# A change to a kernel

A Trainium2 kernel in raw Bass. Each change is traced through the code before it is run; then its result is given, and at the end why.

## The inputs

The reference program's inputs, by name, type and shape:

~~~text
x: float32 [16, 256, 128]
ctx_768: float32 [16, 64, 96]
L0_attn_Wq: float32 [128, 128]
L0_attn_bq: float32 [128]
L0_attn_Wk: float32 [128, 128]
L0_attn_bk: float32 [128]
L0_attn_Wv: float32 [128, 128]
L0_attn_bv: float32 [128]
L0_attn_Wo: float32 [128, 128]
L0_attn_bo: float32 [128]
L0_xattn_Wq: float32 [128, 128]
L0_xattn_bq: float32 [128]
L0_xattn_Wk: float32 [96, 128]
L0_xattn_bk: float32 [128]
L0_xattn_Wv: float32 [96, 128]
L0_xattn_bv: float32 [128]
L0_xattn_W1: float32 [128, 256]
L0_xattn_b1: float32 [256]
L0_xattn_W2: float32 [256, 128]
L0_xattn_b2: float32 [128]
L0_ffn_router_w: float32 [16, 128]
L0_ffn_gate_up_w: float32 [16, 128, 256]
L0_ffn_down_w: float32 [16, 128, 128]
L0_ffn_shared_gate_w: float32 [256, 128]
L0_ffn_shared_up_w: float32 [256, 128]
L0_ffn_shared_down_w: float32 [128, 256]
~~~

## The kernel

This version passes the check below. Parts that the changes do not touch are left out, as marked.

~~~python
import numpy as np
import concourse.bass as bass
from concourse import mybir
from contextlib import ExitStack
F32 = mybir.dt.float32
BF16 = mybir.dt.bfloat16
I32 = mybir.dt.int32
U32 = mybir.dt.uint32
ACT = mybir.ActivationFunctionType
ALU = mybir.AluOpType
AX = mybir.AxisListType
B, S, E = 16, 256, 128
M, EC = 64, 96
H, D = 16, 8
BLOCK, NGLOB = 64, 8
NB = S // BLOCK
PAIRS = H // 2
NT = B * S // 128
NE, TOPK, ED, SD = 16, 2, 128, 256
CAP = B * S + 128
# ... lines 21 to 27 stand in the diff
RUNS = [(GLOBALS[0], 1, 1, 0), (GLOBALS[1], GLOBALS[3] - GLOBALS[1], 4, 1), (GLOBALS[2], GLOBALS[4] - GLOBALS[2], 3, 5)]
G_ORDER = [a + s * i for a, s, c, _ in RUNS for i in range(c)]
assert sorted(G_ORDER) == GLOBALS
Q_PART = (0, 0, 0, 1, 1, 2)
K_PART = (0, 1, 2, 0, 1, 0)
NP = len(Q_PART)
# ... lines 34 to 36 left out
def constant_columns():
    p = np.arange(128)
    c = {}
    c["ident"] = np.eye(128)
# ... lines 41 to 51 left out
    c["experts"] = np.concatenate([np.tile(e, (128, 1)), np.tile(e * CAP, (128, 1)), p[:, None]], axis=1)
    c["ahead"] = np.concatenate([(p[:, None] < p[None, :]), np.ones((128, 128))], axis=1)
    return c
def shape_constants():
    p, t, k = np.arange(128)[:, None, None], np.arange(NT)[None, :, None], np.arange(TOPK)[None, None, :]
    row_of = ((t * 128 + p) * TOPK + k).reshape(128, NT * TOPK)
    return {"constants": np.concatenate(list(constant_columns().values()), axis=1).astype(np.float32),
            "row_of": np.concatenate([row_of, ROWS + 128 * np.arange(2 * NE)[None, :] + np.arange(128)[:, None]], axis=1).astype(np.int32)}
def at_least(eng, sem, value):
    if not isinstance(value, int) or value > 0:
        eng.wait_ge(sem, value)
def decoder(nc, t, out, phases="ABC"):
    ctx = ExitStack()
    with ctx:
        def sb(name, shape, dt=F32):
            return ctx.enter_context(nc.sbuf_tensor(name, shape, dt))
# ... lines 68 to 78 left out
        e_ = Sems("expert_")
        h_ = Sems("shared_")
        g_ = Sems("gather_")
        X = sb("x_rows", [128, NT, E])
        constants = sb("constants", list(t["constants"].shape))
        held, at = {}, 0
# ... lines 85 to 87 left out
        ident, same_head, outside, head_of_row = (held[n] for n in ("ident", "same_head", "outside", "head_of_row"))
# ... lines 89 to 106 left out
        wgu = sb("wgu", [E, NE, 2 * ED])
# ... lines 108 to 148 left out
        wd = kbd[0][:, :, :, :, :].rearrange("p j n a k -> p (j n a k)").bitcast(F32).rearrange("p (e c) -> p e c", c=E)
        zero_rows = sb("zero_rows", [128, 2 * NE - 1 + SLOT])
        row_of = sb("row_of", list(t["row_of"].shape), I32)
        st3, mv3 = sb("st3", [128, 2, 6]), sb("mv3", [128, 2, 2])
        veps3, rstd3 = sb("veps3", [128, 2]), sb("rstd3", [128, 2])
        xn3 = [sb(f"xn3_{i}", [128, 2, TOPK, SLOT]) for i in range(2)]
# ... lines 155 to 158 left out
        topf = sb("topf", [128, 2, TOPK])
        onehot = sb("onehot", [128, NT, TOPK, NE])
        topv = sb("topv", [128, NT, TOPK])
# ... lines 162 to 164 left out
        slots = sb("slots", [128, 2 * TOPK])
        picked = sb("picked", [128, 2, TOPK, NE])
        sloti = [sb(f"sloti{i}", [128, 2 * TOPK], I32) for i in range(2)]
        used = [sb(f"used{i}", [128, NE]) for i in range(2)]
        plan = sb("plan", [128, 6, NE])
        plani = sb("plani", [128, 2, NE], I32)
        tile_of = sb("tile_of", [128, 4])
        tails = sb("tails", [1, NE], I32)
# ... lines 173 to 194 stand in the diff
        ys = nc.dram_tensor("expert_out", (ROWS + 2 * NE * 128, E), F32, kind="Internal").ap()
        def loop2(eng, body, n):
            for k in (0, 1):
                body(k, 0, k)
            with eng.Fori(1, n // 2 - 1) as i:
                for k in (0, 1):
                    body(2 * i + k, i, k)
            for k in (0, 1):
# ... lines 203 to 226 stand in the diff
            with eng.Fori(alone // 2, B // 2 - 1) as i:
                body(2 * i, 0, True, True)
                body(2 * i + 1, 1, True, True)
            body(B - 2, 0, True, False)
            body(B - 1, 1, False, False)
        def numbers(eng, where, most):
            return nc.values_load_multi_w_load_instructions(where, engines=[eng.engine], min_val=0, max_val=most,
                                                            skip_runtime_bounds_check_because="the plan keeps them in range")[1]
        CROSS = "B" in phases
        def routed(b):
            return "C" in phases and (not isinstance(b, int) or 0 <= b < B)
        def wait_apart(eng, *waits):
            held = [(sem, v if isinstance(v, int) else eng.to_reg(v)) for sem, v in waits]
            eng.wait_ge(w_("began"), 1)
            for sem, v in held:
                at_least(eng, sem, v)
# ... lines 243 to 245 left out
        def _(sp):
            def load(dst, src, sem="weights", **how):
                sp.dma_start(dst, src, **how).then_inc(w_(sem), 16)
# ... lines 249 to 277 left out
            def regroup(s, b, p, keys):
                at = 0 if keys else S * p
                at_least(sp, s("pair"), 4 * (b - 1))
                for k in range(3):
                    sp.wait_ge(s("part"), 3 * b + k + 1)
                    for i in range(NP):
                        if Q_PART[i] == k:
                            sp.dma_start(qs[p][16 * i:16 * i + 16, :, :], part[:, k, at:at + S]).then_inc(s("got"), 16)
                        if keys and K_PART[i] == k:
                            sp.dma_start(kbd[p][16 * i:16 * i + 16].rearrange("r j n a k -> r j (n a k)"),
                                         part[:, k, S:3 * S]).then_inc(s("got"), 16)
                    if k == 0 and not keys:
                        sp.dma_start(ckbd[p][0:KROWS, :, :, :].rearrange("r j a k -> r j (a k)"),
                                     ck_scr[:, :, :, bass.ds(2 * M * b, 2 * M)].rearrange("i r j n -> (i r) j n")).then_inc(s("got"), 16)
                        at_least(sp, s("od"), b - 1)
                        sp.dma_start(cvbd[p][:, :, :], cvbd_all[:, bass.ds(b, 1), :, :].squeeze(1)).then_inc(s("got"), 16)
                wait_apart(sp, (s("got"), GOT[keys] * b + GOT[keys]))
            regroup(s_, 0, 0, True)
            sp.wait_ge(w_("ckpart"), 3)
            for i, k in enumerate(K_PART):
                sp.dma_start(ck_scr[i].rearrange("r j n -> (r j) n"), ckpart[:, k].rearrange("p b a k -> p (b a k)")).then_inc(w_("ck_put"), 16)
            sp.wait_ge(w_("ck_put"), 16 * NP)
            load(wgu[:, :, :], t["L0_ffn_gate_up_w"].rearrange("e c h -> c e h"), "experts")
            loop(sp, lambda b, p, one, two: one and regroup(s_, b + 1, 1 - p, True))
            if "B" in phases:
                sp.wait_ge(w_("cv"), 8)
                regroup(c_, 0, 0, False)
                sp.wait_ge(w_("set"), 5)
                for e in range(NE):
                    sp.dma_start(xs[NE * CAP + 128 * e:NE * CAP + 128 * (e + 1), :], zero_rows[:, NE + e:NE + e + SLOT]).then_inc(e_("zeros"), 16)
                sp.wait_ge(s_("pair"), 4 * B)
                load(wd, t["L0_ffn_down_w"].rearrange("e c h -> c e h"), "experts")
                loop(sp, lambda b, p, one, two: one and regroup(c_, b + 1, 1 - p, False))
            ov = out.rearrange("b (u p) c -> p (b u) c", p=128)
            if "C" not in phases:
                sp.wait_ge((c_ if "B" in phases else s_)("x_new"), B)
                sp.dma_start(ov, X[:, :, :]).then_inc(w_("stored"), 16)
                sp.wait_ge(w_("stored"), 16)
                return
            sp.wait_ge(r_("tails"), 1)
            with sp.Fori(0, NE // 4) as i:
                for q, end in enumerate(numbers(sp, tails[0:1, bass.ds(4 * i, 4)], NE * CAP - 128)):
                    sp.dma_start(xs[bass.ds(end, 128), :], zero_rows[:, bass.ds(4 * i + q, SLOT)]).then_inc(e_("zeros"), 16)
# ... lines 321 to 343 stand in the diff
        def _(pool):
            g = nc.gpsimd
            def rstd_of(s, b, mv=mv, veps=veps, rstd=rstd):
                wait_apart(pool, (s("aggr"), 2 * b + 2), (s("norm"), 2 * b))
                g.tensor_scalar(veps[:, :], mv[:, :, 1], EPS, None, ALU.add).then_inc(s("veps"), 1)
                pool.wait_ge(s("veps"), b + 1)
# ... lines 350 to 359 left out
            g.tensor_copy(identb[:, :], ident).then_inc(w_("ordered"), 1)
            g.memset(cvbd_all[:, :, :, :], 0.0).then_inc(w_("zeroed"), 1)
            g.memset(ck32, 0.0).then_inc(w_("zeroed"), 1)
            def add_bias(s, b, bias):
                pool.wait_ge(s("norm"), 2 * b + 2)
                g.tensor_tensor(X[:, bass.ds(2 * b, 2), :], X[:, bass.ds(2 * b, 2), :],
                                bias.unsqueeze(1).to_broadcast([128, 2, E]), ALU.add).then_inc(s("x_biased"), 1)
            def self_start(b, p):
                wait_apart(pool, (s_("xnT"), b + 1), (s_("vtok_ps"), b))
                for first, step, n, to in RUNS:
                    last = g.tensor_copy(xg[:, :, to:to + n],
                                         xnT[:, first:first + step * (n - 1) + 1:step].unsqueeze(1).to_broadcast([128, H, n]))
                last.then_inc(s_("xg"), 1)
                pool.wait_ge(s_("qk32"), 4 * b + 4)
                for dst, of in ((kg, k32), (qg, qkz)):
                    for first, step, n, to in RUNS:
                        src = of[p][:, first:first + step * (n - 1) + 1:step]
                        last = g.tensor_tensor(dst[p][:, :, to:to + n], src.unsqueeze(1).to_broadcast([128, H, n]),
                                               head_of_row[:, :].unsqueeze(2).to_broadcast([128, H, n]), ALU.mult)
                    last.then_inc(s_("kgqg"), 1)
            def self_body(b, p, one, two):
# ... lines 381 to 389 left out
                g.tensor_tensor(v, v, outside[:, :].unsqueeze(2).to_broadcast([128, NB, BLOCK]), ALU.mult).then_inc(s_("gmasked"), 1)
                wait_apart(pool, (s_("gq_rcp"), b + 1))
                g.tensor_scalar(pgq[:, :], pgq[:, :], gstat[:, 3:4], None, ALU.mult).then_inc(s_("gq_norm"), 1)
# ... lines 393 to 405 left out
            g.tensor_copy(zero_rows[:, E:E + 2 * NE].bitcast(I32), row_of[:, NT * TOPK:]).then_inc(w_("set"), 1)
# ... lines 407 to 413 left out
            if "B" in phases:
                def route_slots(b, p):
# ... lines 416 to 420 left out
                    for u in range(2):
                        g.tensor_tensor(picked[:, u, :, :], onehot[:, bass.ds(2 * b + u, 1), :, :].squeeze(1),
                                        rowpos[:, u, :].unsqueeze(1).to_broadcast([128, TOPK, NE]), ALU.mult).then_inc(r_("picked"), 1)
# ... lines 424 to 432 left out
                    g.tensor_copy(xn3[p][:, :, :, E:E + 1].rearrange("p u k o -> p (u k) o").bitcast(I32),
                                  row_of[:, bass.ds(4 * b, 4)].unsqueeze(2)).then_inc(r_("named"), 1)
                    g.tensor_copy(sloti[p][:, :], slots[:, :]).then_inc(r_("slot"), 1)
                def scatter(b, p):
                    wait_apart(pool, (r_("slot"), b + 1), (r_("named"), b + 1), (r_("twin"), b + 1), (r_("sent"), 64 * b))
                    for u in range(2):
                        for k in range(TOPK):
                            pool.indirect_dma_start(xs, bass.IndirectOffsetOnAxis(sloti[p][:, 2 * u + k:2 * u + k + 1], 0),
# ... lines 441 to 447 left out
                def cross_body(b, p, one, two):
                    add_bias(c_, b, rows[:, 1, :])
                    if two:
                        rstd_of(c_, b + 2)
                    route(b, p)
                loop(pool, cross_body, 4)
# ... lines 454 to 464 stand in the diff
            def context_biases():
                dve.wait_ge(w_("setup_ps"), 2)
                v.tensor_tensor(bo_[:, :], MISC[:, 0:E], rows[:, 0, :], ALU.add).then_inc(w_("bo_"), 1)
                v.tensor_tensor(cb1_[:, :], MISC[:, E:E + 2], cols[:, 6:8], ALU.add).then_inc(w_("bo_"), 1)
            def context_parts():
                dve.wait_ge(w_("ck32"), 4)
# ... lines 471 to 477 left out
            def stats(s, b, arrived, st=st, mv=mv):
                arrived(b)
                for u in range(2):
                    v.bn_stats(st[:, u, :], X[:, bass.ds(2 * b + u, 1), :].squeeze(1)).then_inc(s("stats"), 1)
# ... lines 482 to 484 left out
            def normalise(s, b):
                dve.wait_ge(s("rstd"), b + 1)
                at_least(dve, s("xT_ps"), b)
                for u in range(2):
                    v.tensor_scalar(xn[:, u, :], X[:, bass.ds(2 * b + u, 1), :].squeeze(1), mv[:, u, 0:1], rstd[:, u:u + 1],
                                    ALU.subtract, ALU.mult).then_inc(s("norm"), 1)
            def split_rest(s, b, p, n, at=0):
                r = res[:, 0:n]
                dve.wait_ge(s("part"), 3 * b + 1)
                v.tensor_tensor(r, qkz[p][:, 0:n], part[:, 0, at:at + n], ALU.subtract).then_inc(s("res"), 1)
                dve.wait_ge(s("res"), b + 1)
                v.tensor_copy(part[:, 1, at:at + n], r).then_inc(s("part"), 1)
                dve.wait_ge(s("part"), 3 * b + 2)
                v.tensor_tensor(part[:, 2, at:at + n], r, part[:, 1, at:at + n], ALU.subtract).then_inc(s("part"), 1)
            def row_max(s, b, u, half):
                use = 4 * b + 2 * u + half
                dve.wait_ge(s("scores"), use + 1)
                bank = P1[half]
                v.tensor_reduce(nmax[:, u, 8 * half:8 * half + 8], bank[:, :].rearrange("p (h k) -> p h k", k=64),
# ... lines 504 to 515 left out
            def attended(s, b):
# ... lines 517 to 519 left out
                v.tensor_tensor(attT[:, :], OD[:, 0:S], rden[:, :], ALU.mult).then_inc(s("attT"), 1)
# ... lines 521 to 525 left out
            def self_vg(b, p):
                dve.wait_ge(s_("vtok_ps"), b + 1)
                v.tensor_tensor(vg[p][:, :], A1[:, 2 * E:3 * E], same_head[:, :], ALU.mult).then_inc(s_("vg"), 1)
# ... lines 529 to 535 left out
            def self_body(b, p, one, two):
# ... lines 537 to 551 left out
                v.tensor_scalar(gstat[:, 1:2], gstat[:, 0:1], SCALE, None, ALU.mult).then_inc(s_("gq_bias"), 1)
# ... lines 553 to 569 left out
                elif CROSS:
                    dve.wait_ge(s_("xT_ps"), B)
# ... lines 572 to 574 left out
                v.tensor_tensor(gtmp[:, :, :], MISC[:, 0:128].rearrange("p (h g) -> p h g", g=NGLOB),
                                same_head[:, ::D].unsqueeze(2).to_broadcast([128, H, NGLOB]), ALU.mult).then_inc(s_("gtmp"), 1)
# ... lines 577 to 604 left out
            if "B" in phases:
                def cross_end(b):
                    dve.wait_ge(c_("y_ps"), b + 1)
# ... lines 608 to 611 left out
                def route_normalise(b, p):
# ... lines 613 to 616 left out
                    for u in range(2):
                        v.tensor_scalar(xn3[p][:, u, 0, 0:E], X[:, bass.ds(2 * b + u, 1), :].squeeze(1), mv3[:, u, 0:1],
                                        rstd3[:, u:u + 1], ALU.subtract, ALU.mult).then_inc(r_("norm"), 1)
                def route_pick(b):
# ... lines 621 to 628 left out
                    v.tensor_copy(topf[:, :, :], topi[:, :, 0:TOPK]).then_inc(r_("topf"), 1)
                    dve.wait_ge(r_("topf"), b + 1)
                    for u in range(2):
                        v.tensor_tensor(onehot[:, bass.ds(2 * b + u, 1), :, :].squeeze(1), number.unsqueeze(1).to_broadcast([128, TOPK, NE]),
                                        topf[:, u, :].unsqueeze(2).to_broadcast([128, TOPK, NE]), ALU.is_equal).then_inc(r_("onehot"), 1)
                    dve.wait_ge(r_("onehot"), 2 * b + 2)
                    oh = onehot[:, bass.ds(2 * b, 2), :, :]
# ... lines 636 to 643 left out
                def cross_body(b, p, one, two):
# ... lines 645 to 653 left out
                    if not isinstance(b, int) or b > 0:
# ... lines 655 to 667 left out
            if "C" in phases:
                def shared_gated(u, c, bank):
                    dve.wait_ge(h_("silu"), 2 * u + c + 1)
                    at_least(dve, h_("y_ps"), u)
                    v.tensor_tensor(shs[:, c, :], bank[:, :], sgs[:, c, :], ALU.mult).then_inc(h_("h"), 1)
                def shared_end(u, bank):
# ... lines 674 to 688 stand in the diff
                    step[0] += 1
                    ins.then_inc(r_("plan"), 1)
                    dve.wait_ge(r_("plan"), step[0])
                end = used[0]
                dve.wait_ge(r_("slot"), B)
                v.tensor_copy(tails[0:1, :], end[0:1, :]).then_inc(r_("tails"), 1)
# ... lines 695 to 699 left out
                then(v.tensor_tensor_scan(plan[:, CUM, :], plan[:, ONE, :], plan[:, TL, :], 0.0, ALU.mult, ALU.add))
                then(v.tensor_scalar(plan[:, MET, :], plan[:, CUM, :], experts[:, 2 * NE:2 * NE + 1], None, ALU.is_le))
                then(v.tensor_tensor(plan[:, AHEAD, :], plan[:, MET, :], plan[:, TL, :], ALU.mult))
                then(v.tensor_reduce(tile_of[:, 0:1], plan[:, MET, :], AX.X, ALU.add))
                then(v.tensor_reduce(tile_of[:, 1:2], plan[:, AHEAD, :], AX.X, ALU.add))
                then(v.tensor_tensor(tile_of[:, 2:3], experts[:, 2 * NE:2 * NE + 1], tile_of[:, 1:2], ALU.subtract))
                then(v.tensor_scalar(tile_of[:, 2:3], tile_of[:, 2:3], 128.0, None, ALU.mult))
# ... lines 707 to 738 stand in the diff
                    last.then_inc(g_("x_out"), 1)
                dve.wait_ge(h_("x"), B // 2)
                for b in range(B):
                    combine(b)
        @block.scalar
        def _(act):
            a_ = nc.scalar
            def context():
                act.wait_ge(w_("setup_ps"), 1)
                for i in range(2):
                    a_.copy(ctxT[:, 512 * i:512 * i + 512], PS[2 + i][0:EC, :]).then_inc(w_("ctxT"), 1)
                act.wait_ge(w_("zeroed"), 2)
                for i in range(2):
                    act.wait_ge(w_("setup_ps"), 2 + i + 1)
                    for a in range(2):
                        h = slice(64 * a, 64 * a + 64)
                        a_.activation(ck32[h, 8 * i:8 * i + 8, a, :], PS[4 + i][h, :].rearrange("p (b k) -> p b k", k=M), ACT.Identity,
                                      bias=cols[h, 4:5]).then_inc(w_("ck32"), 1)
                for i in range(4):
                    act.wait_ge(w_("setup_ps"), 4 + i + 1)
                    value_cells(a_, cvbd_all[:, 4 * i:4 * i + 4, :, :], PS[CV_BANKS[i]], w_("cv"))
                act.wait_ge(w_("setup_ps"), 9)
                a_.copy(rwT[:, :], PS[4][:, 0:NE]).then_inc(w_("turned"), 1)
                for i in range(2):
                    a_.copy(shT[:, 3 * i:3 * i + 3, :], PS[5 + i][:, 0:384].rearrange("p (i c) -> p i c", i=3)).then_inc(w_("turned"), 1)
            def self_start(b, p):
                act.wait_ge(s_("xT_ps"), b + 1)
                at_least(act, s_("vtok_ps"), b)
                a_.copy(xnT[:, :], A0[:, 0:S]).then_inc(s_("xnT"), 1)
            def first_part(s, b, p, n, made, got, at=0):
                act.wait_ge(s("qk32"), made)
                at_least(act, s("got"), got)
                a_.copy(part[:, 0, at:at + n], qkz[p][:, 0:n]).then_inc(s("part"), 1)
            def self_start2(b, p):
                act.wait_ge(s_("qk_ps"), 2 * b + 2)
                a_.activation(qkz[p][:, 0:S], A0[:, 0:S], ACT.Identity, bias=cols[:, 0:1]).then_inc(s_("qk32"), 1)
                kz = qkz[p][:, S:3 * S].rearrange("p (n a k) -> p n a k", a=2, k=BLOCK)
                for a in range(2):
                    h = slice(64 * a, 64 * a + 64)
                    a_.activation(kz[h, :, a, :], A0[h, S:2 * S].rearrange("p (n k) -> p n k", k=BLOCK), ACT.Identity,
                                  bias=cols[h, 1:2]).then_inc(s_("qk32"), 1)
                first_part(s_, b, p, 3 * S, 4 * b + 3, GOT[True] * b)
                a_.activation(k32[p][:, :], A0[:, S:2 * S], ACT.Identity, bias=cols[:, 1:2]).then_inc(s_("qk32"), 1)
            def self_start_values(b, p):
                act.wait_ge(s_("vdup_ps"), b + 1)
                value_cells(a_, vbd[p][:, :, :, :], A1, s_("vbd"))
            def self_start3(b, p):
                act.wait_ge(s_("vtok_ps"), b + 1)
                act.wait_ge(s_("vg"), b + 1)
                a_.copy(vtok[p][:, :, :], A1[:, 0:2 * E].rearrange("p (u c) -> p u c", u=2)).then_inc(s_("vtok"), 1)
# ... lines 789 to 795 left out
            def cross_start(b, p):
                act.wait_ge(c_("xT_ps"), b + 1)
                a_.copy(xnT[:, :], A0[:, 0:S]).then_inc(c_("xnT"), 1)
            def cross_start2(b, p):
                act.wait_ge(c_("q_ps"), b + 1)
                a_.activation(qkz[p][:, 0:S], A0[:, 0:S], ACT.Identity, bias=cols[:, 3:4]).then_inc(c_("qk32"), 1)
                if isinstance(b, int) and b == 0:
                    act.wait_ge(s_("got"), GOT[True] * B)
                first_part(c_, b, p, S, b + 1, GOT[False] * (b - 1), p * S)
            def cross_hidden(b):
                act.wait_ge(c_("h_ps"), b + 1)
                for i in range(2):
                    a_.activation(hT[:, i, :], MISC[:, i * S:(i + 1) * S], ACT.Relu, bias=cb1_[:, i:i + 1]).then_inc(c_("h"), 1)
            def self_body(b, p, one, two):
# ... lines 810 to 826 left out
                a_.activation(probs_g[:, :], P2[0][:, 0:S], ACT.Exp, scale=SCALE).then_inc(s_("gexp"), 1)
# ... lines 828 to 830 left out
                a_.copy(pgqT[:, :, :], MISC[:, 0:256].rearrange("p (u c) -> p u c", u=2)).then_inc(s_("pgqT"), 1)
# ... lines 832 to 838 left out
            if "B" in phases:
                def route_turn(b):
                    act.wait_ge(r_("xT_ps"), b + 1)
                    at_least(act, r_("logit_ps"), b)
                    a_.copy(x3s[:, :], A1[:, 0:S]).then_inc(r_("xnT"), 1)
                    a_.copy(x3T[:, bass.ds(S * b, S)], A1[:, 0:S]).then_inc(r_("xnT"), 1)
                def route_twin(b, p):
                    act.wait_ge(r_("norm"), 2 * b + 2)
                    a_.copy(xn3[p][:, :, 1, 0:E], xn3[p][:, :, 0, 0:E]).then_inc(r_("twin"), 1)
                def route_logits(b):
                    act.wait_ge(r_("logit_ps"), b + 1)
                    at_least(act, r_("topi"), 2 * b)
                    a_.copy(logits[:, :, :], MISC[:, 0:2 * NE].rearrange("p (u e) -> p u e", e=NE)).then_inc(r_("logits"), 1)
                def route_counts(b):
                    act.wait_ge(r_("count_ps"), b + 1)
                    at_least(act, r_("rowpos"), 2 * b)
                    a_.copy(counts[:, :, :], MISC[:, 0:3 * NE].rearrange("p (i e) -> p i e", e=NE)).then_inc(r_("counts"), 1)
                def cross_body(b, p, one, two):
# ... lines 857 to 860 left out
                    if not isinstance(b, int) or b > 0:
# ... lines 862 to 879 left out
            if "C" in phases:
                act.wait_ge(r_("both"), B)
                a_.activation(gate[:, :], topv[:, :, :].rearrange("p t k -> p (t k)"), ACT.Exp, scale=-1.0).then_inc(g_("gate_exp"), 1)
                def shared_silu(u, c, bank):
                    act.wait_ge(h_("gu_ps"), 2 * u + c + 1)
                    at_least(act, h_("h"), 2 * (u - 1) + c + 1)
                    a_.activation(sgs[:, c, :], bank[:, :], ACT.Silu).then_inc(h_("silu"), 1)
# ... lines 887 to 911 stand in the diff
            pe.wait_ge(w_("weights"), 16 * W_LOADS)
            def context():
                pe.wait_ge(w_("later"), 16 * W_LATER)
                for i in range(B * M // 128):
                    last = tr(PS[2 + i // 4][0:EC, (i % 4) * 128:(i % 4) * 128 + 128], ctx_rows[:, i, :], ident[:, :])
                last.then_inc(w_("setup_ps"), 1)
                mm(MISC[:, 0:E], cols[:, 2:3].to_broadcast([128, 128]), wo[:, :], start=True, stop=True)
                for i in range(2):
                    last = mm(MISC[:, E + i:E + i + 1], cw1[:, i * 128:(i + 1) * 128], cols[:, 5:6], start=True, stop=True)
# ... lines 921 to 923 left out
                for i in range(2):
                    mm(PS[4 + i][:, :], cwk[:, :], ctxT[:, 512 * i:512 * i + 512], start=True, stop=True).then_inc(w_("setup_ps"), 1)
                for i in range(4):
                    if CV_BANKS[i] == 7:
                        pe.wait_ge(w_("bo_"), 2)
                    for j in range(4):
                        bb = 4 * i + j
                        for a in range(2):
                            last = mm(PS[CV_BANKS[i]][64 * a:64 * a + 64, j * 128:(j + 1) * 128], ctxT[:, bb * M:(bb + 1) * M], cwv[:, :],
# ... lines 933 to 936 left out
                tr(PS[4][:, 0:NE], rw_rows[:, :], ident[0:NE, 0:NE])
                for i in range(6):
                    last = tr(PS[5 + i // 3][:, (i % 3) * 128:(i % 3) * 128 + 128], sh_rows[:, i, :], ident[:, :])
                last.then_inc(w_("setup_ps"), 1)
                pe.wait_ge(w_("turned"), 3)
# ... lines 942 to 944 left out
            def columns(s, b, free):
                pe.wait_ge(s("norm"), 2 * b + 2)
                at_least(pe, s("qk32"), free * b)
                for u in range(2):
                    last = tr(A0[:, u * 128:(u + 1) * 128], xn[:, u, :], ident[:, :])
                last.then_inc(s("xT_ps"), 1)
            def self_project(b, p):
                pe.wait_ge(s_("xnT"), b + 1)
                for i, w in enumerate((wq, wk)):
                    mm(A0[:, i * S:(i + 1) * S], w[:, :], xnT[:, :], start=True, stop=True).then_inc(s_("qk_ps"), 1)
# ... lines 955 to 992 left out
            def cross_project(b, p):
                pe.wait_ge(c_("xnT"), b + 1)
                mm(A0[:, 0:S], cwq[:, :], xnT[:, :], start=True, stop=True).then_inc(c_("q_ps"), 1)
            def self_body(b, p, one, two):
# ... lines 997 to 1001 left out
                pe.wait_ge(s_("got"), GOT[True] * b + GOT[True])
                for u in range(2):
                    for half in range(2):
                        if u == 0:
                            at_least(pe, s_("mT") if half else s_("nmax"), (3 * b if half else 4 * b))
                        else:
                            pe.wait_ge(s_("nmax"), 4 * b + half + 1)
# ... lines 1009 to 1026 left out
                mm(MISC[:, 0:S], qg[p][:, :, :].rearrange("p h g -> p (h g)"), k32[p][:, :], start=True, stop=True).then_inc(s_("gq_ps"), 1)
# ... lines 1028 to 1053 left out
                mm(P2[0][:, 0:S], shift_glob[SHIFT:128, :], qs[p][SHIFT:128, 0, :], start=False, stop=True).then_inc(s_("gk_ps"), 1)
# ... lines 1055 to 1060 left out
                mm(OD[:, S:2 * S], same_head[:, :], probs_g[:, :], start=False, stop=True, skip_group_check=True).then_inc(s_("od"), 1)
# ... lines 1062 to 1077 left out
            if "B" in phases:
# ... lines 1079 to 1083 left out
                def cross_out(b):
# ... lines 1085 to 1088 left out
                    last.then_inc(c_("y_ps"), 1)
                def route_turn(b, p):
# ... lines 1091 to 1094 left out
                    last.then_inc(r_("xT_ps"), 1)
# ... lines 1096 to 1100 left out
                def route_count(b):
# ... lines 1102 to 1106 left out
                    mm(MISC[:, 2 * NE:3 * NE], aheadb[:, 128:256], both[:, 1, :], start=False, stop=True).then_inc(r_("count_ps"), 1)
                def cross_body(b, p, one, two):
                    if one:
                        columns(c_, b + 1, 1)
                    pe.wait_ge(c_("got"), GOT[False] * b + GOT[False])
                    for u in range(2):
                        for half in range(2):
                            if u == 0:
                                at_least(pe, c_("mT") if half else c_("nmax"), (3 * b if half else 4 * b))
                            else:
                                pe.wait_ge(c_("nmax"), 4 * b + half + 1)
# ... lines 1118 to 1127 left out
                    if not isinstance(b, int) or b > 0:
# ... lines 1129 to 1132 left out
                    def pair(i):
                        pe.wait_ge(c_("mT"), 3 * b + (2 if i < 2 else 3))
                        for jj, j in enumerate(STEP_PAIRS[i]):
                            last = mm(P2[i % 2][:, jj * S:(jj + 1) * S], ckbd[p][:, j, :, :].rearrange("p a k -> p (a k)"), qs[p][:, j, :],
# ... lines 1137 to 1166 left out
                        at_least(pe, r_("counts"), b)
                        route_logits(b)
                        route_count(b)
            if "C" in phases:
                def shared_in(u, c, banks):
                    at_least(pe, h_("h"), 2 * u + c - (0 if banks is SHARED_IN else 1))
# ... lines 1173 to 1233 stand in the diff
        src = bank[64 * a:64 * a + 64, :].rearrange("p (ng jj a d) -> p ng jj a d", jj=2, a=2, d=D)[:, :, :, a, :]
        full = dst[64 * a:64 * a + 64].rearrange("p n (g jj) c -> p (n g) (jj c)", jj=2)
        for jj in range(2):
            cell = jj * 48 + a * D
            last = eng.copy(full[:, :, cell:cell + D], src[:, :, jj, :])
        last.then_inc(sem, 1)
# ... lines 1240 to 1257 left out
~~~

## The check

Each version is built for the chip and then run in the instruction-level simulator with its race detector on. The run must end, and the outputs must be finite and agree with the reference within bounds. A version can fail by a data race, a semaphore race, a deadlock, NaN or inf, wrong values, a read of memory that it has not written, or a refusal by the build. The simulator fills memory that was never written with NaN and refuses most reads of bytes that still belong to an earlier tile.

## Change 1, to the kernel above

~~~diff
--- before.py
+++ after.py
@@ -21,7 +21,7 @@
 TILES = B * S * TOPK // 128 + NE
 ROWS = B * S * TOPK
 SLOT = E + 16
-RING = 8
+RING, BACK = 16, 8
 EPS = 1e-5
 SCALE = 1.0 / float(np.sqrt(D))
 GLOBALS = [int(g) for g in np.linspace(0, S - 1, NGLOB)]
@@ -173,22 +173,21 @@
         tile_row = sb("tile_row", [1, 2, 128], I32)
         gate = sb("gate", [128, NT * TOPK])
         xt = [sb(f"xt{i}", [128, SLOT]) for i in range(RING)]
-        xtT = [sb(f"xtT{i}", [E, 128]) for i in range(2)]
-        sg = [sb(f"sg{i}", [128, ED]) for i in range(2)]
-        eh = [sb(f"eh{i}", [128, ED]) for i in range(2)]
-        ehT = [sb(f"ehT{i}", [ED, 128]) for i in range(2)]
-        ey = [sb(f"ey{i}", [128, E]) for i in range(4)]
+        turned = [sb(f"turned{i}", [128, 2 * 2 * 128]) for i in range(2)]
+        sg = [sb(f"sg{i}", [128, 2, ED]) for i in range(2)]
+        eh = [sb(f"eh{i}", [128, 2, ED]) for i in range(2)]
+        ey = [sb(f"ey{i}", [128, 2, E]) for i in range(4)]
         sgs = probs[:, 0:4, :].rearrange("p (c i) n -> p c (i n)", c=2)
         shs = probs[:, 4:8, :].rearrange("p (c i) n -> p c (i n)", c=2)
         ring_space = [qs[0][:, :, :].rearrange("p j q -> p (j q)"), qs[1][:, :, :].rearrange("p j q -> p (j q)"),
                       kbd[1][:, :, :, :, :].rearrange("p j n a k -> p (j n a k)")]
         yrow = [ring_space[min(i // 2, 2)][:, 1024 * (i - 2 * min(i // 2, 2)):1024 * (i - 2 * min(i // 2, 2)) + 1024].bitcast(F32)
-                .rearrange("p (k c) -> p k c", c=E) for i in range(RING)]
+                .rearrange("p (k c) -> p k c", c=E) for i in range(BACK)]
         CV_BANKS = (2, 3, 6, 7)
         PS = [ctx.enter_context(nc.psum_tensor(f"ps{i}", [128, 512], F32)) for i in range(8)]
         A0, A1, MISC = PS[0], PS[1], PS[7]
         P1, P2, OD = PS[2:4], PS[4:6], PS[6]
-        XT, GU, HT, YT = PS[0], PS[1:3], PS[3], PS[4]
+        TT, GU, YT = PS[0:2], PS[2:4], PS[4]
         SHARED_IN, SHARED_OUT = PS[5:7], PS[7]
         ck_scr = nc.dram_tensor("ck_scr", (NP, 2 * D, PAIRS, 2 * B * M), BF16, kind="Internal").ap()
         xs = nc.dram_tensor("expert_in", (NE * CAP + NE * 128, SLOT), F32, kind="Internal").ap()
@@ -203,24 +202,32 @@
                 body(n - 2 + k, n // 2 - 1, k)
         EARLY = 2
         MIXED = B // 2 - EARLY
-        def skewed(eng, stages, n, mixed=None):
-            most = max(lag for _, lag in stages)
-            def at(k, i, q):
-                for f, lag in stages:
-                    if not isinstance(k, int) or 0 <= k - lag < n:
-                        f(k - lag, i - (lag + RING - 1 - q) // RING, (q - lag) % RING)
-            for k in range(RING):
-                at(k, 0, k)
-            with eng.Fori(1, MIXED + 1) as i:
-                for q in range(RING):
+        TURNS = RING // 2
+        STEPS = TILES // 2
+        MIXES = MIXED // 2
+        def step_loop(eng, step, most, before=None, mixed=None):
+            if before:
+                before(0)
+            for s in range(TURNS):
+                step(s, 0, s)
+            with eng.Fori(1, MIXES + 1) as i:
+                if before:
+                    before(i)
+                for q in range(TURNS):
+                    step(TURNS * i + q, i, q)
                     if mixed:
-                        mixed(i + EARLY - 1, q)
-                    at(RING * i + q, i, q)
-            with eng.Fori(MIXED + 1, n // RING) as i:
-                for q in range(RING):
-                    at(RING * i + q, i, q)
-            for k in range(n, n + most):
-                at(k, k // RING, k % RING)
+                        mixed(2 * i + EARLY - 2 + q // 4, q % 4)
+            with eng.Fori(MIXES + 1, STEPS // TURNS) as i:
+                if before:
+                    before(i)
+                for q in range(TURNS):
+                    step(TURNS * i + q, i, q)
+            if most and before:
+                before(STEPS // TURNS)
+            for s in range(STEPS, STEPS + most):
+                step(s, s // TURNS, s % TURNS)
+        def due(m):
+            return not isinstance(m, int) or 0 <= m < STEPS
         def loop(eng, body, alone=2):
             for b in range(alone):
                 body(b, b % 2, True, True)
@@ -321,23 +328,27 @@
             sp.wait_ge(e_("zeros"), 16 * 2 * NE)
             sp.wait_ge(r_("sent"), 64 * B)
             sp.wait_ge(e_("tile_row"), 1)
-            def tile_in(k, i, p):
-                wait_apart(sp, (e_("xT_ps"), k - 3), (e_(f"out{p % 4}"), 16 * (2 * i + p // 4 - 1) if not isinstance(i, int) or i > 0 else 0))
-                first = sp.value_load(tile_row[0:1, 0, bass.ds(k, 1)], min_val=0, max_val=NE * CAP + 128 * (NE - 1))
-                sp.dma_start(xt[p][:, :], xs[bass.ds(first, 128), :]).then_inc(e_(f"in{p % 4}"), 16)
-            skewed(sp, [(tile_in, 0)], TILES)
+            first = []
+            def load_first(i):
+                first[:] = numbers(sp, tile_row[0:1, 0, bass.ds(RING * i, RING)], NE * CAP + 128 * (NE - 1))
+            def tiles_in(s, i, q):
+                wait_apart(sp, (e_("tt_ps"), s - 3 if not isinstance(s, int) or s > 3 else 0),
+                           *(((e_(f"out{q % 4}"), 32 * (2 * i + q // 4 - 1)),) if not isinstance(i, int) or i > 0 else ()))
+                for p in (2 * q, 2 * q + 1):
+                    sp.dma_start(xt[p][:, :], xs[bass.ds(first[p], 128), :]).then_inc(e_(f"in{q % 4}"), 16)
+            step_loop(sp, tiles_in, 0, load_first)
             def rows_back(b):
-                got, base = (g_(f"got{b % 4}"), 0) if b % RING < 4 else (e_(f"in{b % 4}"), 16 * (TILES // 4))
-                sp.dma_start(yrow[b % RING][:, :, :].rearrange("p (u k) c -> p u (k c)", k=TOPK),
+                got, base = (g_(f"got{b % 4}"), 0) if b % BACK < 4 else (e_(f"in{b % 4}"), 16 * (TILES // 4))
+                sp.dma_start(yrow[b % BACK][:, :, :].rearrange("p (u k) c -> p u (k c)", k=TOPK),
                              ys[512 * b:512 * (b + 1), :].rearrange("(u p k) c -> p u (k c)", p=128, k=TOPK)).then_inc(got, 16)
             for q in range(4):
                 sp.wait_ge(e_(f"out{q}"), 16 * (TILES // 4))
-            for b in range(RING):
+            for b in range(BACK):
                 rows_back(b)
             for b in range(B):
                 sp.wait_ge(g_("x_out"), b + 1)
-                if b + RING < B:
-                    rows_back(b + RING)
+                if b + BACK < B:
+                    rows_back(b + BACK)
                 sp.dma_start(ov[:, 2 * b:2 * b + 2, :], X[:, 2 * b:2 * b + 2, :]).then_inc(w_("stored"), 16)
             sp.wait_ge(w_("stored"), 16 * B)
         @block.gpsimd
@@ -454,11 +465,13 @@
                 route(B, 0)
                 route(B + 1, 1)
             if "C" in phases:
-                def rows_out(k, i, p):
-                    wait_apart(pool, (e_("y"), k + 1))
-                    pool.indirect_dma_start(ys, bass.IndirectOffsetOnAxis(xt[p][:, E:E + 1].bitcast(I32), 0),
-                                            ey[p % 4][:, :], None).then_inc(e_(f"out{p % 4}"), 16)
-                skewed(pool, [(rows_out, 0)], TILES)
+                def rows_out(s, i, q):
+                    wait_apart(pool, (e_("y"), s + 1))
+                    for j in range(2):
+                        p = 2 * q + j
+                        pool.indirect_dma_start(ys, bass.IndirectOffsetOnAxis(xt[p][:, E:E + 1].bitcast(I32), 0),
+                                                ey[q % 4][:, j, :], None).then_inc(e_(f"out{q % 4}"), 16)
+                step_loop(pool, rows_out, 0)
         @block.vector
         def _(dve):
             v = nc.vector
@@ -674,15 +687,11 @@
                     dve.wait_ge(h_("y_ps"), u + 1)
                     xu = X[:, bass.ds(4 * u, 4), :]
                     v.tensor_tensor(xu, bank[:, :].rearrange("p (t c) -> p t c", t=4), xu, ALU.add).then_inc(h_("x"), 1)
-                def shared(u):
-                    for c in range(2):
-                        shared_gated(u, c, (SHARED_IN[1], GU[1])[c])
-                    shared_end(u, (SHARED_OUT, HT)[u])
                 def mixed(u, q):
-                    if q in (1, 4):
-                        shared_gated(u, q // 4, SHARED_IN[1])
-                    if q == 7:
-                        shared_end(u, SHARED_OUT)
+                    if q == 0:
+                        shared_end(u - 1, SHARED_OUT)
+                    if q in (1, 2):
+                        shared_gated(u, q - 1, SHARED_IN[1])
                 COUNT, TL, CUM, MET, AHEAD, ONE = range(6)
                 step = [0]
                 def then(ins):
@@ -707,32 +716,41 @@
                 then(v.scalar_tensor_tensor(tile_of[:, 2:3], tile_of[:, 0:1], float(CAP), tile_of[:, 2:3], ALU.mult, ALU.add))
                 then(v.tensor_scalar(tile_of[:, 2:3], tile_of[:, 2:3], float(NE * CAP + 128 * (NE - 1)), None, ALU.min))
                 v.tensor_scalar(tile_of[:, 3:4], tile_of[:, 0:1], float(NE - 1), None, ALU.min).then_inc(e_("tile_of"), 1)
-                shared(0)
+                shared_gated(0, 0, SHARED_IN[1])
+                shared_gated(0, 1, GU[1])
+                shared_end(0, YT)
                 dve.wait_ge(e_("map_ps"), 1)
-                v.tensor_copy(tile_row[0:1, :, :], XT[0:1, 0:256].rearrange("p (i k) -> p i k", i=2)).then_inc(e_("tile_row"), 1)
-                shared(1)
+                v.tensor_copy(tile_row[0:1, :, :], TT[0][0:1, 0:256].rearrange("p (i k) -> p i k", i=2)).then_inc(e_("tile_row"), 1)
+                shared_gated(1, 0, SHARED_IN[1])
+                shared_gated(1, 1, GU[1])
                 dve.wait_ge(g_("gate_exp"), 1)
                 then(v.tensor_scalar(gate[:, :], gate[:, :], 1.0, None, ALU.add))
                 then(v.reciprocal(gate[:, :], gate[:, :]))
-                def tile(k, i, p):
-                    dve.wait_ge(e_("silu"), k + 1)
-                    at_least(dve, e_("hT_ps"), k - 1)
-                    p = p % 2
-                    v.tensor_tensor(eh[p][:, :], GU[p][:, ED:2 * ED], sg[p][:, :], ALU.mult).then_inc(e_("h"), 1)
-                def tile_end(k, i, p):
-                    dve.wait_ge(e_("y_ps"), k + 1)
-                    at_least(dve, e_(f"out{p % 4}"), 16 * (2 * i + p // 4))
-                    v.tensor_copy(ey[p % 4][:, :], YT[:, 0:E]).then_inc(e_("y"), 1)
-                skewed(dve, [(tile, 0), (tile_end, 2)], TILES, mixed)
+                def gated(m, p):
+                    dve.wait_ge(e_("silu"), m + 1)
+                    at_least(dve, e_("tt_ps"), m + 2)
+                    up = GU[p][:, :].rearrange("p (j h) -> p j h", j=2)[:, :, ED:2 * ED]
+                    v.tensor_tensor(eh[p][:, :, :], up, sg[p][:, :, :], ALU.mult).then_inc(e_("h"), 1)
+                def evict(m, q, before):
+                    dve.wait_ge(e_("y_ps"), m + 1)
+                    at_least(dve, e_(f"out{q % 4}"), 32 * before)
+                    v.tensor_copy(ey[q % 4][:, :, :], YT[:, 0:2 * E].rearrange("p (j c) -> p j c", j=2)).then_inc(e_("y"), 1)
+                def step(s, i, q):
+                    if due(s - 1):
+                        gated(s - 1, (q + 1) % 2)
+                    if due(s - 4):
+                        evict(s - 4, q, 2 * i + q // 4 - 1)
+                step_loop(dve, step, 4, None, mixed)
+                shared_end(B // 2 - 1, SHARED_OUT)
                 def combine(b):
-                    got, base = (g_(f"got{b % 4}"), 0) if b % RING < 4 else (e_(f"in{b % 4}"), 16 * (TILES // 4))
-                    dve.wait_ge(got, base + 16 * (b // RING + 1))
+                    got, base = (g_(f"got{b % 4}"), 0) if b % BACK < 4 else (e_(f"in{b % 4}"), 16 * (TILES // 4))
+                    dve.wait_ge(got, base + 16 * (b // BACK + 1))
                     for u in range(2):
                         xu = X[:, 2 * b + u:2 * b + u + 1, :].squeeze(1)
                         for k in range(TOPK):
                             if k:
                                 dve.wait_ge(g_("first"), 2 * b + u + 1)
-                            last = v.scalar_tensor_tensor(xu, yrow[b % RING][:, 2 * u + k, :], gate[:, 4 * b + 2 * u + k:4 * b + 2 * u + k + 1], xu,
+                            last = v.scalar_tensor_tensor(xu, yrow[b % BACK][:, 2 * u + k, :], gate[:, 4 * b + 2 * u + k:4 * b + 2 * u + k + 1], xu,
                                                           ALU.mult, ALU.add)
                             if k == 0:
                                 last.then_inc(g_("first"), 1)
@@ -887,25 +905,26 @@
                 for u in range(EARLY):
                     for c in range(2):
                         shared_silu(u, c, (SHARED_IN[0], GU[0])[c])
+                def copy(s, p):
+                    act.wait_ge(e_("tt_ps"), s + 1)
+                    at_least(act, e_("gu_ps"), s - 1)
+                    at_least(act, e_("y_ps"), s - 4)
+                    a, z = 0 if due(s) else 256, 512 if due(s - 3) else 256
+                    a_.copy(turned[p][:, a:z], TT[p][:, a:z]).then_inc(e_("turned"), 1)
+                def silu(m, p):
+                    act.wait_ge(e_("gu_ps"), m + 1)
+                    at_least(act, e_("h"), m - 1)
+                    gates = GU[p][:, :].rearrange("p (j h) -> p j h", j=2)[:, :, 0:ED]
+                    a_.activation(sg[p][:, :, :], gates, ACT.Silu).then_inc(e_("silu"), 1)
+                def step(s, i, q):
+                    if due(s) or due(s - 3):
+                        copy(s, q % 2)
+                    if due(s - 1):
+                        silu(s - 1, (q + 1) % 2)
                 def mixed(u, q):
-                    if q in (1, 4):
-                        shared_silu(u, q // 4, SHARED_IN[0])
-                def turn(k, i, p):
-                    act.wait_ge(e_("xT_ps"), k + 1)
-                    at_least(act, e_("gu_ps"), k - 1)
-                    p = p % 2
-                    a_.copy(xtT[p][:, :], XT[:, 0:128]).then_inc(e_("xtT"), 1)
-                def silu(k, i, p):
-                    act.wait_ge(e_("gu_ps"), k + 1)
-                    at_least(act, e_("h"), k - 1)
-                    p = p % 2
-                    a_.activation(sg[p][:, :], GU[p][:, 0:ED], ACT.Silu).then_inc(e_("silu"), 1)
-                def turn_h(k, i, p):
-                    act.wait_ge(e_("hT_ps"), k + 1)
-                    at_least(act, e_("y_ps"), k - 1)
-                    p = p % 2
-                    a_.copy(ehT[p][:, :], HT[:, 0:128]).then_inc(e_("ehT"), 1)
-                skewed(act, [(turn, 0), (silu, 1), (turn_h, 2)], TILES, mixed)
+                    if q in (0, 1):
+                        shared_silu(u, q, SHARED_IN[0])
+                step_loop(act, step, 3, None, mixed)
         @block.tensor
         def _(pe):
             mm, tr = nc.tensor.matmul, nc.tensor.transpose
@@ -1173,61 +1192,75 @@
                     for k in range(2):
                         last = mm(banks[k][:, :], shT[:, 2 * k + c, :], x3T[:, bass.ds(512 * u, 512)], start=True, stop=True)
                     last.then_inc(h_("gu_ps"), 1)
-                def shared_out(u, half, bank):
-                    if half == 0:
-                        pe.wait_ge(h_("h"), 2 * u + 2)
-                        at_least(pe, h_("x"), u)
-                    for j in (2 * half, 2 * half + 1):
+                def shared_out(u, bank):
+                    pe.wait_ge(h_("h"), 2 * u + 2)
+                    at_least(pe, h_("x"), u)
+                    for j in range(4):
                         for c in range(2):
                             last = mm(bank[:, j * E:(j + 1) * E], shs[:, c, j * 128:(j + 1) * 128], shT[:, 4 + c, :], start=(c == 0), stop=(c == 1))
-                    if half == 1:
-                        last.then_inc(h_("y_ps"), 1)
+                    last.then_inc(h_("y_ps"), 1)
                 def shared(u):
                     shared_in(u, 0, SHARED_IN)
                     shared_in(u, 1, GU)
-                    for half in range(2):
-                        shared_out(u, half, (SHARED_OUT, HT)[u])
+                    shared_out(u, (YT, SHARED_OUT)[u])
                 def mixed(u, q):
-                    if q in (0, 3):
-                        shared_in(u, q // 3, SHARED_IN)
-                    if q in (6, 7):
-                        shared_out(u, q - 6, SHARED_OUT)
+                    if q in (0, 1):
+                        shared_in(u, q, SHARED_IN)
+                    if q == 3:
+                        shared_out(u, SHARED_OUT)
                 pe.wait_ge(r_("xnT"), 2 * B)
                 pe.wait_ge(c_("x_new"), B)
                 pe.wait_ge(r_("counts"), B)
                 shared(0)
                 pe.wait_ge(e_("tile_of"), 1)
                 for i in range(2):
-                    last = tr(XT[0:1, i * 128:(i + 1) * 128], tile_of[:, 2 + i:3 + i], ident[:, :])
+                    last = tr(TT[0][0:1, i * 128:(i + 1) * 128], tile_of[:, 2 + i:3 + i], ident[:, :])
                 last.then_inc(e_("map_ps"), 1)
                 shared(1)
-                pe.wait_ge(h_("x"), EARLY)
+                pe.wait_ge(h_("x"), 1)
+                pe.wait_ge(h_("h"), 4)
                 pe.wait_ge(e_("tile_row"), 1)
                 pe.wait_ge(w_("experts"), 32)
-                def expert_of(k):
-                    return pe.value_load(tile_row[0:1, 1, bass.ds(k, 1)], min_val=0, max_val=NE - 1)
-                def turn(k, i, p):
-                    pe.wait_ge(e_(f"in{p % 4}"), 16 * (2 * i + p // 4 + 1))
-                    at_least(pe, e_("xtT"), k)
-                    tr(XT[:, 0:128], xt[p][:, 0:E], ident[:, :]).then_inc(e_("xT_ps"), 1)
-                def gate_up(k, i, p):
-                    which = expert_of(k)
-                    p = p % 2
-                    pe.wait_ge(e_("xtT"), k + 1)
-                    at_least(pe, e_("h"), k - 1)
-                    mm(GU[p][:, 0:2 * ED], xtT[p][:, :], wgu[:, bass.ds(which, 1), :].squeeze(1), start=True, stop=True).then_inc(e_("gu_ps"), 1)
-                def turn_h(k, i, p):
-                    p = p % 2
-                    pe.wait_ge(e_("h"), k + 1)
-                    at_least(pe, e_("ehT"), k)
-                    tr(HT[:, 0:128], eh[p][:, :], ident[:, :]).then_inc(e_("hT_ps"), 1)
-                def down(k, i, p):
-                    which = expert_of(k)
-                    p = p % 2
-                    pe.wait_ge(e_("ehT"), k + 1)
-                    at_least(pe, e_("y"), k)
-                    mm(YT[:, 0:E], ehT[p][:, :], wd[:, bass.ds(which, 1), :].squeeze(1), start=True, stop=True).then_inc(e_("y_ps"), 1)
-                skewed(pe, [(turn, 0), (gate_up, 1), (turn_h, 2), (down, 3)], TILES, mixed)
+                expert = {}
+                def load_experts(i):
+                    where = i if isinstance(i, int) else 1
+                    tiles = range(-8 if where else 0, RING - 2 if where < STEPS // TURNS else 0)
+                    held = numbers(pe, tile_row[0:1, 1, bass.ds(RING * i + tiles[0], len(tiles))], NE - 1)
+                    expert.clear()
+                    expert.update(zip(tiles, held))
+                def turns(s, i, q):
+                    at_least(pe, e_("turned"), s - 1)
+                    if due(s):
+                        pe.wait_ge(e_(f"in{q % 4}"), 32 * (2 * i + q // 4 + 1))
+                        for j in range(2):
+                            last = tr(TT[q % 2][:, 128 * j:128 * j + 128], xt[2 * q + j][:, 0:E], ident[:, :])
+                    if due(s - 3):
+                        pe.wait_ge(e_("h"), s - 2)
+                        for j in range(2):
+                            last = tr(TT[q % 2][:, 256 + 128 * j:384 + 128 * j], eh[(q + 1) % 2][:, j, :], ident[:, :])
+                    last.then_inc(e_("tt_ps"), 1)
+                def gate_up(m, p, tile):
+                    pe.wait_ge(e_("turned"), m + 1)
+                    at_least(pe, e_("h"), m - 1)
+                    for j in range(2):
+                        last = mm(GU[p][:, 2 * ED * j:2 * ED * j + 2 * ED], turned[p][:, 128 * j:128 * j + 128],
+                                  wgu[:, bass.ds(expert[tile + j], 1), :].squeeze(1), start=True, stop=True)
+                    last.then_inc(e_("gu_ps"), 1)
+                def down(m, p, tile):
+                    pe.wait_ge(e_("turned"), m + 4)
+                    at_least(pe, e_("y"), m)
+                    for j in range(2):
+                        last = mm(YT[:, E * j:E * j + E], turned[p][:, 256 + 128 * j:384 + 128 * j],
+                                  wd[:, bass.ds(expert[tile + j], 1), :].squeeze(1), start=True, stop=True)
+                    last.then_inc(e_("y_ps"), 1)
+                def step(s, i, q):
+                    if due(s) or due(s - 3):
+                        turns(s, i, q)
+                    if due(s - 1):
+                        gate_up(s - 1, (q + 1) % 2, 2 * q - 2)
+                    if due(s - 4):
+                        down(s - 4, (q + 1) % 2, 2 * q - 8)
+                step_loop(pe, step, 4, load_experts, mixed)
 W_LOADS, W_LATER = 6, 19
 def value_cells(eng, dst, bank, sem):
     for a in range(2):
~~~

### Trace

1. The diff, hunk by hunk.
 - Constants: `RING` becomes 16 and `BACK = 8` is added.
 - Buffers: sixteen `xt`; `turned` replaces `xtT` and `ehT`; `sg`, `eh` and `ey` gain a pair dimension. Banks: `TT` = PS0–1, `GU` = PS2–3, `YT` = PS4.
 - `skewed` becomes `step_loop`, with `TURNS`, `STEPS`, `MIXES` and `due`.
 - SP: `tiles_in` loads two tiles per step, and `rows_back` uses `BACK`.
 - Pool: `rows_out` sends two scatters per step.
 - Vector: `mixed`, early shared work, `gated`, `evict`, `combine` indices.
 - Scalar: one `copy` evicts both transposes; `silu` works on pairs.
 - Tensor: `turns`, `gate_up`, `down`, `load_experts`, shared work. Semaphores: `tt_ps`, `turned`, `gu_ps`, `h`, `y_ps`, `y`, `in*`, `out*`.

2. Loop counts. `TILES` = 16·256·2/128 + 16 = 80, so `STEPS` = 40, `TURNS` = 8 and `STEPS // TURNS` = 5. `MIXED` = 6 and `MIXES` = 3. The prologue is s = 0..7, the first Fori takes i = 1..3, the second i = 4 (s = 32..39), and the tail is s = 40..40+most−1. `mixed(2 * i + EARLY - 2 + q // 4, q % 4)` gives u = 2,3 at i = 1 and 6,7 at i = 3, so every u from 2 to 7 appears once.

3. Space. Per partition, `xt` adds 8·576 = 4608 B; `turned` less the two removed pairs adds 2048 B; `sg`, `eh` and `ey` add 1024, 1024 and 2048 B. Growth is 10752 B. Many allocations stand in left-out lines, so the total cannot be formed.

4. Do the input slots and `in*` counts hold? `tiles_in` at s = 8i+q reuses `xt[2q]`, last used at step s−8. It waits for `out{q%4}` at 32·(2i + q//4 − 1), which is 32 at i = 1, q = 0: exactly step 0's two scatters. The loads of steps s and s−4 share a semaphore, but `tt_ps >= s - 3` means `turns(s-4)` has completed, after it waited for the full count of step s−4. The Trainium skill's DMA page says only the full 16 per DMA shows that data landed; here both 16s are awaited as 32·(2i + q//4 + 1). After 10 steps per residue the count is 320, matching `16 * (TILES // 4)`, the base that `combine` uses.

5. Output slots. `evict(s - 4, q, 2 * i + q // 4 - 1)` writes `ey[q % 4]`, whose earlier reader is step s−8's scatter in step-loop time, that is, rows m−4 for m = s−4. At s = 8 the wait is 32, which is rows 0. Rows m are issued only after `y` reaches m+1, after that wait, so increments of two generations do not mix.

6. Register-held tile numbers. In Fori, `load_experts` covers offsets −8..13 from 16i: at i = 4, indices 56..77 of 80. `gate_up` needs 2q−2 and 2q−1, at most 13; `down` needs 2q−8, at least −8. The tail load at i = 5 covers −8..−1, and q = 0 asks for −2 and −1 while `down` asks for −8..−1. All keys exist. How many registers may be live at once, the Trainium skill does not say; no finding rests on that.

7. PSUM. Each `GU` bank takes 2·256 fp32 = 512 columns, one bank exactly. `turns` writes `TT[q % 2]` after `turned >= s - 1`, so copy s−2 has ended while copy s−1 reads the other bank. `gate_up(m)` waits `h >= m - 1`, freeing `GU[m%2]` of both its readers. `down(m)` waits `y >= m`. The second `start=True` in a bank clears bits, not data, and nothing accumulates across the pair, so values stand.

8. SBUF parities. `turned[(q+1)%2]` in `gate_up` is m = s−1's buffer. In `down`, copy step m+3 = s−1 has the same parity and is awaited as `turned >= m + 4`. `eh[(q+1)%2]` in `turns` is m = s−3's buffer, awaited as `h >= s - 2`. In early steps `z` = 256 keeps the copy off columns that `turns` has not written yet.

9. Shared work. PE waits `h_("x") >= 1` before using `YT` and `h_("h") >= 4` before using `GU`. `shared_end(1)` comes in `mixed(2, 0)`, before `shared_out(2)` at q = 3, which waits `h_x >= 2`. The last `shared_end(7)` follows the loop. In the first mixed trip no circular order appears: PE's `shared_in(u, 1)` needs DVE's gate of c = 0, issued at the same q after a step whose inputs PE has already issued.

10. Does every wait in `copy` stay reachable to the last step? The waits are `tt_ps >= s + 1`, `gu_ps >= s - 1` and `y_ps >= s - 4`. First trips: s = 0 and 1 skip the second wait; s = 2 wants 1, given by `gate_up(0)` at PE step 1. Middle: s = 20 wants `gu_ps` 19, given by `gate_up(18)` at PE step 19. These close.

11. Tail of the same function. Scalar runs `step_loop(act, step, 3, None, mixed)`, so s = 40, 41, 42. `due(s - 3)` is true for 37, 38 and 39, so `copy(42, 0)` is called. Its wait values are `tt_ps` 43, `gu_ps` 41 and `y_ps` 38. PE calls `gate_up` under `if due(s - 1)`, that is for m = 0..39 only, with one `last.then_inc(e_("gu_ps"), 1)` each. The total is 40.

12. Could the 41st increment come from elsewhere? The shared expert increments `h_("gu_ps")`, made by another `Sems` prefix. In the printed lines `e_("gu_ps")` has no other producer. Does `at_least` skip it? The value 41 is a positive integer, so `eng.wait_ge(sem, value)` is emitted. Step 41 wants 40 and passes; step 42 wants 41 and cannot.

13. Consequences. ACT stops before `turned` reaches 43. PE's `down(39)` waits `turned >= 39 + 4` = 43 and stops. `y_ps` stays at 39, DVE's `evict(39)` waits for 40, Pool's `rows_out(39)` waits for `y >= 40`, and SP's `out3 >= 320` is stuck at 288. Rows never come back and no output is stored.

14. Other tail waits, for comparison. `gated(39)` needs `tt_ps` 41, and `turns` increments 43 times (s = 0..42). `silu(39)` needs `gu_ps` 40. PE `turns(42)` needs `turned` 41 and `h` 40. Only the `gu_ps` bound in `copy` outruns its producer.

15. Weighing. The overrun is certain on every schedule, since it is a plain count: 41 wanted, 40 produced. No race, unwritten read or illegal operand was found before it. The unformed space total and the register budget could only bring an earlier refusal. The forecast is a hang at the last transpose eviction, found by the simulator stopping.

Verdict before the run: it deadlocks (chance of passing: 3 in 100).

### Result

The version deadlocked.

~~~text
DeadlockException: Deadlock detected!
simulate(): machine quiescent with 5 timeline(s) still parked — deadlock:
  The program has branches, so an instruction said to be still to come may never run.
  Core 0: ACT is stuck at I-4561 (EventSemaphore, just before kernel.py:913): expert_gu_ps (Sem248) is 40 and must be >= 41. Everything found on this core that adds to it has run; PE I-7619 (Matmult, kernel.py:1246) is the last in program order.
  Core 0: SP is stuck at I-911 (DMACopy, kernel.py:342): expert_out3 (Sem129) is 288 and must be >= 320. PL I-1906 (DMACopy, kernel.py:472) adds 16 on each pass of its loop, and PL is stuck in that loop at I-1937; 3 more instructions would add to it.
  Core 0: DVE is stuck at I-3582 (EventSemaphore, just before kernel.py:737): expert_y_ps (Sem225) is 39 and must be >= 40. PE I-7691 (Matmult, kernel.py:1253) would add 1, but comes 4 instructions after I-7677, where PE is stuck.
  Core 0: PE is stuck at I-7677 (EventSemaphore, just before kernel.py:1253): expert_turned (Sem249) is 42 and must be >= 43. ACT I-4562 (TensorCopy, kernel.py:913) would add 1, but comes 1 instruction after I-4561, where ACT is stuck.
  Core 0: PL is stuck at I-1937 (RegisterMove, just before kernel.py:472): expert_y (Sem170) is 39 and must be >= 40. DVE I-3583 (TensorCopy, kernel.py:737) would add 1, but comes 1 instruction after I-3582, where DVE is stuck.
~~~

## Trying a fix

Steps 11 to 13 already found this. ACT is parked in `copy(42, 0)`, where `expert_gu_ps` is 40 and `at_least(act, e_("gu_ps"), s - 1)` asks for 41. The repair must drop only the count of the absent `gate_up(40)`, since that copy writes columns 256 to 511 alone.

~~~diff
--- before.py
+++ after.py
@@ -908,5 +908,6 @@
                 def copy(s, p):
                     act.wait_ge(e_("tt_ps"), s + 1)
-                    at_least(act, e_("gu_ps"), s - 1)
+                    if due(s - 2):
+                        at_least(act, e_("gu_ps"), s - 1)
                     at_least(act, e_("y_ps"), s - 4)
                     a, z = 0 if due(s) else 256, 512 if due(s - 3) else 256
~~~

`due(s - 2)` names the `gate_up` that the wait counts. Steps 2 to 41 keep their wait, steps 0 and 1 had none, and step 42 keeps `tt_ps` 43 and `y_ps` 38, which guard its source and its slot. `turned` then reaches 43, `y_ps` and `y` reach 40 and `out3` reaches 320. No space is added. What stays unproved is the never reached return of rows and `combine`, whose counts of 320 plus 16 per use agree. Chance of passing: 91 in 100.

The patched version passed the check.

The patched version passed, so the drain ends and the rows come back with right values; it was not run on a chip. The patch cures the fault: step 42 drops a bound on columns it does not write, and no overlap or part of the change is given up. The forecast's "counts of 320 plus 16 per use" fits only the `in*` semaphores, where `base` is `16 * (TILES // 4)`; the `got*` semaphores start from 0.

## Why change 1 failed

A wait for at least a count can pass only if the program holds that many increments. The printed code asks for 41 and makes 40, and the message says that everything found on the core that adds to `expert_gu_ps` has run. Before the change, `turn` and `turn_h` were separate stages, and `skewed` ran `turn` for k = 0..79 only, so its `gu_ps` bound never exceeded 78 of 80.

A chip would hang too (not run): the Trainium skill's page on debugging hangs names unsatisfiable semaphore waits as a cause.

The trace in hindsight. Step 11 decided the case by taking the three tail steps by hand, and step 12 found no other producer in the printed lines; both hold, and the message agrees. Step 14's comparison also holds on recount, and the patched version, which changed that one bound alone, ran to the end.

Step 3 rested on left-out allocations and said so. The results settle its space doubt and step 6's register doubt as far as the build goes, since both versions were built and run.

To carry over. When a pipelined loop is rewritten so that one instruction serves two stages, run its drain steps by hand: compare each wait's value in the last step with the producer's total increments, since a reuse wait written for the early stage can outrun it.
